# A change to a kernel

A Trainium2 kernel in raw Bass. Each change is traced through the code before it is run; then its result is given, and at the end why.

## The inputs

From the reference program:

~~~python
kernel_name = 'mk_rec_standalone_d1_rec_r8_b27c3e'
~~~

The reference program's inputs, by name, type and shape:

~~~text
r_x: float32 [2048, 256, 32]
r_y: float32 [2048, 256]
r_error0: float32 [2048]
r_gate0: float32 [2048, 8]
L0_rec_We: float32 [32, 24]
L0_rec_Ue: float32 [32, 24]
L0_rec_be: float32 [24]
L0_rec_Wx: float32 [8, 32, 32]
L0_rec_Ws: float32 [8, 32, 32]
L0_rec_bk: float32 [8, 32]
L0_rec_enc_w1: float32 [500, 64]
L0_rec_enc_b1: float32 [64]
L0_rec_enc_w2: float32 [64, 16]
L0_rec_enc_b2: float32 [16]
L0_rec_gate_w: float32 [16, 8]
L0_rec_gate_b: float32 [8]
L0_rec_lstm_wih1: float32 [16, 64]
L0_rec_lstm_whh1: float32 [16, 64]
L0_rec_lstm_b1: float32 [64]
L0_rec_lstm_wih2: float32 [16, 64]
L0_rec_lstm_whh2: float32 [16, 64]
L0_rec_lstm_b2: float32 [64]
~~~

## The kernel

This version passes the check below. Parts that the changes do not touch are left out, as marked.

~~~python
from contextlib import ExitStack
import numpy as np
import concourse.bass as bass
import concourse.mybir as mybir
from concourse.alu_op_type import AluOpType as ALU
FP32, FP16 = mybir.dt.float32, mybir.dt.float16
ACT = mybir.ActivationFunctionType
AX = mybir.AxisListType.X
BATCH, STEPS, D_IN = 2048, 256, 32
MEM, C, S, TRAJ, H, ENC = 20, 8, 32, 24, 16, 64
P = 128
GROUPS = 2
HF, Q = 2, 4
TILES = HF * Q
GB = TILES * P
COLS = HF * P
INP = TRAJ + 1
NS = C * S
PER_TILE = 5
HT = MEM // PER_TILE
HROWS = PER_TILE * INP
WINDOW = 10
LOOPS = (STEPS - 1) // PER_TILE
DEPTH = 3
TABLE = 2 * MEM + 3
PADDED = STEPS + PER_TILE - 1
ZR = Q * TRAJ
ER = Q * INP
Z_AT = COLS
HALF = P // 2
TENSOR_HEAD = 0
ENTRY_ROWS = (slice(0, HALF), slice(HALF, P))
HIST_INC = 16 * Q
CAND_ORDER = (3, 0, 1, 2)
PIECES = ((0, 0), (1, 0), (0, 1))
assert 1 + LOOPS * PER_TILE == STEPS and HT * PER_TILE == MEM
def recurrent_kernel(nc, x_l, y_l, y, error0, gate0, w, ident_c, columns_c, out):
    ctx = ExitStack()
    with ctx:
        def sb(name, shape, dt=FP32):
            return ctx.enter_context(nc.sbuf_tensor(name, shape, dt))
        def ps(name):
            return ctx.enter_context(nc.psum_tensor(name, [P, 512], FP32))
        def sem(name):
            return ctx.enter_context(nc.semaphore(name))
        ident = sb("ident", [P, P])
        columns = sb("columns", [P, 6])
        set_scale = [columns[:, c:c + 1] for c in range(2)]
        err_rows, be_col, enc1_bias, enc2_bias = (columns[:, c:c + 1] for c in range(2, 6))
        ones16 = sb("ones16", [P, P], FP16)
        w_we = sb("w_we", [P, P])
        w_ue = sb("w_ue", [P, P])
        w_x = sb("w_x", [P, NS])
        w_s = sb("w_s", [P, NS])
        cand_bias = sb("cand_bias", [P, HF * NS], FP16)
        cand_bias_low = sb("cand_bias_low", [P, HF * NS], FP16)
        enc1_table = sb("enc1_table", [P, TABLE, 2, ENC], FP16)
        w_hist = sb("w_hist", [P, PER_TILE, HT, 2, ENC], FP16)
        w_now = sb("w_now", [P, 2, P])
        w_enc2 = sb("w_enc2", [P, 2 * H])
        cell_w = [sb(f"cell_w{n}", [P, HF, 4, HALF]) for n in range(2)]
        gate_w = sb("gate_w", [P, TILES * C])
        cell_bias = sb("cell_bias", [P, 2, 4])
        gate_bias_stage = sb("gate_bias_stage", [1, TILES * C])
        gate_bias_low = sb("gate_bias_low", [1, TILES * C], FP16)
        gate_bias = sb("gate_bias", [P, TILES * C], FP16)
        ones = sb("ones", [P, TILES])
        x_sb = sb("x_sb", [P, PER_TILE, GROUPS, COLS])
        y_rows = sb("y_rows", [Q, PER_TILE, GROUPS, COLS])
        ys = sb("ys", [P, BATCH // P, STEPS])
        preds = sb("preds", [P, BATCH // P, STEPS])
        err_ring = sb("err_ring", [P, BATCH // P, WINDOW])
        hist = sb("hist", [P, 2, HT, BATCH], FP16)
        state = sb("state", [P, GROUPS, HF, Q, S])
        state_t = sb("state_t", [P, GROUPS, COLS])
        entry = sb("entry", [P, GROUPS, COLS])
        entry_parts = sb("entry_parts", [P, GROUPS, 2, COLS], FP16)
        a_sb = sb("a_sb", [P, GROUPS, 512])
        cell_in = [sb(f"cell_in{n}", [P, GROUPS, HF, P]) for n in range(2)]
# ... lines 80 to 102 left out
        cand_ps = [ps(f"cand_ps{q}") for q in range(Q)]
        a_ps = [ps(f"a_ps{g}") for g in range(GROUPS)]
        chain = [ps(f"chain{g}") for g in range(GROUPS)]
        s_load, s_biases, s_table, s_zero, s_parts, s_fix, s_prep, s_ready = (
            sem(n) for n in ("s_load", "s_biases", "s_table", "s_zero", "s_parts", "s_fix", "s_prep", "s_ready"))
        s_out, s_ys, s_hist0 = sem("s_out"), sem("s_ys"), sem("s_history_zero")
        s_x = [sem(f"s_x_slot{u}") for u in range(PER_TILE)]
# ... lines 110 to 112 left out
        (q_trps, q_st, q_zps, q_enc, q_predps, q_err, q_eh, q_el, q_aps, q_a, q_inps, q_in,
         q_candps) = (
            sem(f"q_{n}") for n in ("trps", "st", "zps", "enc", "predps", "err", "eh", "el", "aps", "a",
                                    "inps", "in", "candps"))
        q_keptfrom = sem("q_keptfrom")
        q_mulpool = [sem(f"q_mulpool{q}") for q in range(2)]
        q_cand = [sem(f"q_cand{q}") for q in range(Q)]
        q_mul = [sem(f"q_mul{pair}") for pair in range(2)]
        q_cps, q_gates, q_added, q_cell, q_tanhc, q_h = (
            [sem(f"q_{n}{c}") for c in range(2)]
            for n in ("cps", "gates", "added", "cell", "tanhc", "h"))
        (q_hnext, q_logps, q_peak, q_logit, q_exp, q_total, q_recip, q_weighted, q_fresh, q_gate,
         q_errsum, q_theta, q_onetheta, q_kept, q_pred, q_ring, q_predout) = (
            sem(f"q_{n}") for n in ("hnext", "logps", "peak", "logit", "exp", "total", "recip", "weighted",
                                    "fresh", "gate", "errsum", "theta", "onetheta", "kept", "pred",
                                    "ring", "predout"))
        q_out_gate = [sem(f"q_out_gate{c}") for c in range(2)]
        q_in_high = sem("q_in_high")
        q_bias = [sem(f"q_bias{c}") for c in range(2)]
        q_hkept = sem("q_hkept")
        q_sum = [[sem(f"q_sum{hf}_{pair}") for pair in range(2)] for hf in range(HF)]
        block = ctx.enter_context(nc.Block())
        def x_slot(u):
            return (1 + u) % PER_TILE
        def w_slot(u):
            return u % PER_TILE
        def run_phases(eng, phase, turn_start=None, head_slot=None):
            items = [None] * DEPTH
            for p in range(GROUPS):
                items = [(p, p + 1, -1)] + items[:DEPTH - 1]
                phase(items, None)
            with nc.Fori(0, LOOPS, engines=[eng.engine], hint_back_edge=True, head_slot=head_slot) as turn:
                base = eng.snap(turn * (GROUPS * PER_TILE))
                extra = turn_start(turn) if turn_start else None
                items = [(g, eng.snap(base + (g + 1)), -1) for g in reversed(range(GROUPS))]
                for u in range(PER_TILE):
                    for g in range(GROUPS):
                        n = eng.snap(base + (GROUPS * (u + 1) + g + 1))
                        items = [(g, n, u)] + items[:DEPTH - 1]
                        phase(items, extra)
            items = [(g, GROUPS * (STEPS - 1) + g + 1, -1) for g in reversed(range(GROUPS))]
            for p in range(DEPTH - 1):
                items = [None] + items[:DEPTH - 1]
                phase(items, "end")
        def load_by(eng):
            def load(dst, src):
                eng.dma_start(dst, src).then_inc(s_load, 16)
                loads[0] += 16
            return load
# ... lines 162 to 165 left out
        AGENT_ROWS = (high_rows, low_rows)
        @block.sync
        def _(sp):
# ... lines 169 to 179 left out
            for t in range(PER_TILE):
                sp.dma_start(x_sb[:, t, :, :].rearrange("p g b -> p (g b)"), x_l[P * t:P * t + P, :])\
                    .then_inc(s_x[t], 16)
                sp.dma_start(y_rows[0:Q, t, :, :].rearrange("p g b -> p (g b)"), y_l[Q * t:Q * t + Q, :])\
                    .then_inc(s_y[t], 16)
            sp.wait_ge(s_parts, 1)
            sp.dma_start(gate_bias[1:2, :], gate_bias_low[0:1, :]).then_inc(s_fix, 16)
            sp.dma_start(cand_bias[1:P:D_IN, :], cand_bias_low[0:P:D_IN, :]).then_inc(s_fix, 16)
            def history_weights(slot, start):
                sp.dma_start(w_hist[:, slot, :, :, :],
                             enc1_table[:, bass.ds(start, HT, PER_TILE), :, :])\
                    .then_inc(s_wh[slot], 16)
            sp.wait_ge(s_ready, 1)
            history_weights(w_slot(-1), PER_TILE)
            history_weights(0, PER_TILE + 1)
            history_weights(1, PER_TILE + 2)
            def turn_start(turn):
                here = sp.snap((turn % HT) * BATCH)
                after = sp.snap(((turn + 1) % HT) * BATCH)
                table = sp.snap((turn % HT) * PER_TILE)
                ahead_x = sp.snap(turn * (PER_TILE * P))
                ahead_y = sp.snap(turn * (PER_TILE * Q))
                return here, after, table, ahead_x, ahead_y
            def phase(items, extra):
                if items[0] is None:
                    return
                g, n, u = items[0]
                if extra is not None:
                    here, after, table, ahead_x, ahead_y = extra
                    if g == 0:
                        before = items[1][1]
                        start = sp.snap(table + (u + 3 + PER_TILE))
                        x_at = sp.snap(ahead_x + P * (u + PER_TILE))
                        y_at = sp.snap(ahead_y + Q * (u + PER_TILE))
                        sp.wait_ge(q_candps, before)
                        sp.wait_ge(q_err, before)
                        sp.wait_ge(q_aps, before)
                        history_weights((u + 2) % PER_TILE, start)
                        sp.dma_start(x_sb[:, u, :, :].rearrange("p g b -> p (g b)"),
                                     x_l[bass.ds(x_at, P), :]).then_inc(s_x[u], 16)
                        sp.dma_start(y_rows[0:Q, u, :, :].rearrange("p g b -> p (g b)"),
                                     y_l[bass.ds(y_at, Q), :]).then_inc(s_y[u], 16)
                slot = (1 + u) % PER_TILE
                rows = slice(INP * slot, INP * slot + INP)
                if extra is None:
                    at = [GB * g + COLS * q for q in range(Q)]
                else:
                    tile_at = after if u == PER_TILE - 1 else here
                    at = [sp.snap(tile_at + (GB * g + COLS * q)) for q in range(Q)]
                sp.wait_ge(q_el, n)
                sp.wait_ge(q_aps, n)
                dst = hist[rows, :, :, :].rearrange("r a k b -> r a (k b)")
                for q in range(Q):
                    sp.dma_start(dst[:, :, bass.ds(at[q], COLS)], entry_parts[q:ER:Q, g, :, :])\
                        .then_inc(s_hist[g], 16)
# ... lines 235 to 237 left out
            for u in range(PER_TILE):
                sp.wait_ge(s_x[u], 16 * (LOOPS + 1))
                sp.wait_ge(s_y[u], 16 * (LOOPS + 1))
            sp.wait_ge(q_predout, GROUPS * STEPS)
            sp.dma_start(out.rearrange("(n p) t -> p n t", p=P), preds[:, :, :]).then_inc(s_out, 16)
            sp.wait_ge(s_out, 16)
        @block.tensor
        def _(pe):
            pe.wait_ge(s_ready, 1)
            pe.wait_ge(s_fix, 16 * 2)
            def state_transpose(item, hf):
                g, n, u = item
                for pair in range(2):
                    pe.wait_ge(q_sum[hf][pair], n)
                last = nc.tensor.matmul(chain[g][:, P * hf:P * hf + P],
                                        state[:, g, hf, :, :].rearrange("p q s -> p (q s)"),
                                        ident[:, :], is_transpose=True, start=False, stop=True,
                                        skip_group_check=True)
                if hf == HF - 1:
                    last.then_inc(q_trps, 1)
            def prediction_transpose(item):
                g, n, u = item
                pe.wait_ge(q_pred, n)
                pe.wait_ge(q_cand[0], n)
                for hf in range(HF):
                    last = nc.tensor.matmul(cand_ps[0][0:Q, P * hf:P * hf + P],
                                            pred_now[:, g, Q * hf:Q * hf + Q], ident[:, :], is_transpose=True, start=True, stop=True,
                                            skip_group_check=True)
                last.then_inc(q_predps, 1)
            def x_wait(item, extra):
                g, n, u = item
                if g == 0:
                    pe.wait_ge(s_x[x_slot(u)], extra[0][u] if extra else 16)
            def encoded_x(item, extra):
                g, n, u = item
                x_wait(item, extra)
                pe.wait_ge(q_mul[1], n)
                for rows in ENTRY_ROWS:
                    nc.tensor.matmul(chain[g][rows, Z_AT:Z_AT + COLS], w_we[:, rows], x_sb[:, x_slot(u), g, :],
                                     start=True, stop=False, skip_group_check=True)
            def encoded_s(item):
                g, n, u = item
                pe.wait_ge(q_st, n)
                for rows in ENTRY_ROWS:
                    last = nc.tensor.matmul(chain[g][rows, Z_AT:Z_AT + COLS], w_ue[:, rows], state_t[:, g, :],
                                            start=False, stop=True, skip_group_check=True)
                last.then_inc(q_zps, 1)
            def quarter(t, q):
                return t[D_IN * q:D_IN * q + D_IN]
            def candidates_bias(item):
                g, n, u = item
                for q in CAND_ORDER:
                    pe.wait_ge(q_cand[q], n)
                for q in range(Q):
                    rows = slice(D_IN * q, D_IN * q + D_IN)
                    nc.tensor.matmul(cand_ps[q][:, :], ones16[rows, :], cand_bias[rows, :],
                                     start=True, stop=False, skip_group_check=True)
            def candidates_x(item):
                g, n, u = item
                for hf in range(HF):
                    for q in range(Q):
                        rows = slice(D_IN * q, D_IN * q + D_IN)
                        nc.tensor.matmul(cand_ps[q][:, NS * hf:NS * hf + NS],
                                         x_sb[rows, x_slot(u), g, P * hf:P * hf + P], w_x[rows, :],
                                         start=False, stop=False, skip_group_check=True)
            def candidates_s(item):
                g, n, u = item
                for hf in range(HF):
                    for q in range(Q):
                        rows = slice(D_IN * q, D_IN * q + D_IN)
                        last = nc.tensor.matmul(cand_ps[q][:, NS * hf:NS * hf + NS],
                                                state_t[rows, g, P * hf:P * hf + P], w_s[rows, :],
                                                start=False, stop=True, skip_group_check=True)
                last.then_inc(q_candps, 1)
            def history_waits(item, extra):
                g, n, u = item
                if g == 0:
                    pe.wait_ge(s_wh[w_slot(u)], extra[1][u] if extra else 16)
                if extra:
                    pe.wait_ge(s_hist[g], extra[2][u])
            def history(item, kk, first=0, end=len(PIECES)):
                g, n, u = item
                k = HT - 1 - kk
                for t in range(first, end):
                    wp, xp = PIECES[t]
                    for half in range(2):
                        at = GB * g + 512 * half
                        nc.tensor.matmul(a_ps[g][ENC * half:ENC * half + ENC, :],
                                         w_hist[0:HROWS, w_slot(u), kk, wp, :],
                                         hist[0:HROWS, xp, k, at:at + 512],
                                         start=(kk == 0 and t == 0), stop=False, skip_group_check=True)
            def encoder1_now(item):
                g, n, u = item
                pe.wait_ge(q_err, n)
                pe.wait_ge(q_enc, n)
                for p in range(2):
                    for rows in CELL0_OUT:
                        last = nc.tensor.matmul(a_ps[g][rows, COLS * p:COLS * p + COLS], w_now[0:ER, p, rows],
                                                entry[0:ER, g, :], start=False, stop=True,
                                                skip_group_check=True)
                last.then_inc(q_aps, 1)
            def encoder2(item):
                g, n, u = item
                pe.wait_ge(q_a, n)
                for p in range(2):
                    for hf in range(HF):
                        at = AGENT_ROWS[hf].start + 2 * H * p
                        last = nc.tensor.matmul(a_ps[g][at:at + 2 * H, 0:P], w_enc2[:, :],
                                                a_sb[:, g, COLS * p + P * hf:COLS * p + P * hf + P],
                                                start=True, stop=True, skip_group_check=True)
                last.then_inc(q_inps, 1)
            def cell_gates(item, c):
                g, n, u = item
                if c == 0:
                    pe.wait_ge(q_in, n)
                    pe.wait_ge(q_in_high, n)
                else:
                    pe.wait_ge(q_hkept, n)
                    pe.wait_ge(q_h[0], n)
                pe.wait_ge(q_bias[c], n)
                for r in range(4):
                    for hf in range(HF):
                        rows = (CELL0_OUT, CELL1_OUT)[c][hf]
                        last = nc.tensor.matmul(chain[g][rows, P * r:P * r + P], cell_w[c][:, hf, r, :],
                                                cell_in[c][:, g, hf, :], start=False, stop=True,
                                                skip_group_check=True)
                last.then_inc(q_cps[c], 1)
            def logit_bias(item):
                g, n, u = item
                pe.wait_ge(q_out_gate[1], n)
                pe.wait_ge(q_gates[1], n)
                for rows in CELL0_OUT:
                    nc.tensor.matmul(chain[g][rows, 0:TILES * C], ones16[:, rows], gate_bias[:, :],
                                     start=True, stop=False, skip_group_check=True)
            def gate_logits(item):
                g, n, u = item
                pe.wait_ge(q_h[1], n)
                for rows in CELL0_OUT:
                    last = nc.tensor.matmul(chain[g][rows, 0:TILES * C], h_second[:, g, rows], gate_w[:, :],
                                            start=False, stop=True, skip_group_check=True)
                last.then_inc(q_logps, 1)
            def turn_start(turn):
                x_count = [pe.snap(turn * 16 + 16)] * (PER_TILE - 1) + [pe.snap(turn * 16 + 32)]
                w_count = x_count
                entries = [pe.snap(turn * (HIST_INC * PER_TILE) + HIST_INC * (1 + u)) for u in range(PER_TILE)]
                return x_count, w_count, entries
            def phase(items, extra):
                new, cur, old = items
                if cur:
                    history(cur, 2, 0, 2)
                    state_transpose(cur, 0)
                    state_transpose(cur, 1)
                    history(cur, 2, 2, 3)
                    prediction_transpose(cur)
                    encoded_s(cur)
                if new:
                    history_waits(new, extra)
                    history(new, 0, 0, 1)
                if cur:
                    history(cur, 3, 0, 2)
                if old:
                    logit_bias(old)
                    gate_logits(old)
                if cur:
                    history(cur, 3, 2, 3)
                    encoder1_now(cur)
                if new:
                    history(new, 0, 1, 3)
                    history(new, 1, 0, 1)
                if cur:
                    encoder2(cur)
                if new:
                    history(new, 1, 1, 3)
                if cur:
                    cell_gates(cur, 0)
                    candidates_bias(cur)
                    candidates_x(cur)
                    candidates_s(cur)
                if new:
                    encoded_x(new, extra)
                if cur:
                    cell_gates(cur, 1)
            run_phases(pe, phase, turn_start, {pe.engine: TENSOR_HEAD})
        @block.scalar
        def _(act):
            load = load_by(act)
            act.dma_start(enc1_stage, w["encoder"]).then_inc(s_table, 16)
            act.dma_start(gate_bias_stage[:, :], w["gate_b"]).then_inc(s_biases, 16)
            for n in range(2):
# ... lines 427 to 432 left out
            act.dma_start(ys[:, :, :], y.rearrange("(n p) t -> p n t", p=P)).then_inc(s_ys, 16)
            act.wait_ge(s_ready, 1)
            def state_take(item):
                g, n, u = item
                act.wait_ge(q_trps, n)
                nc.scalar.activation(state_t[:, g, :], chain[g][:, 0:COLS], ACT.Copy).then_inc(q_st, 1)
            def encoded(item):
                g, n, u = item
                act.wait_ge(q_zps, n)
                nc.scalar.activation(entry[0:ZR, g, :], chain[g][0:ZR, Z_AT:Z_AT + COLS], ACT.Tanh,
                                     bias=be_col[0:ZR, 0:1]).then_inc(q_enc, 1)
            def entry_high(item):
                g, n, u = item
                act.wait_ge(q_err, n)
                act.wait_ge(q_enc, n)
                nc.scalar.activation(entry_parts[0:ER, g, 0, :], entry[0:ER, g, :], ACT.Copy)\
                    .then_inc(q_eh, 1)
            def encoder1(item):
                g, n, u = item
                act.wait_ge(q_aps, n)
                nc.scalar.activation(a_sb[:, g, :], a_ps[g][:, :], ACT.Relu, bias=enc1_bias[:, 0:1])\
                    .then_inc(q_a, 1)
            def agent_input(item, hf):
                g, n, u = item
                rows = AGENT_ROWS[hf]
                act.wait_ge(q_hnext, n)
                act.wait_ge(q_inps, n)
                nc.scalar.activation(cell_in[0][rows, g, hf, :], a_ps[g][rows, 0:P], ACT.Relu,
                                     bias=enc2_bias[rows, 0:1]).then_inc(q_in, 1)
            def candidates(item, q):
                g, n, u = item
                if q == CAND_ORDER[0]:
                    act.wait_ge(q_candps, n)
                if q // 2 == 1:
                    act.wait_ge(q_mul[1], n)
                else:
                    act.wait_ge(q_mulpool[q], n)
                ins = nc.scalar.activation(cand[:, g, q // 2, :, q % 2, :, :].rearrange("p h s c -> p h (s c)"),
                                           cand_ps[q][:, :].rearrange("p (h k) -> p h k", h=HF), ACT.Tanh)
                ins.then_inc(q_cand[q], 1)
            def bias_of_cell(item, c):
                g, n, u = item
                act.wait_ge(q_out_gate[0] if c else q_enc, n)
                nc.scalar.activation(chain[g][:, :].rearrange("p (r b) -> p r b", r=4),
                                     cell_bias[:, c, :].rearrange("p (r o) -> p r o", o=1).to_broadcast([P, 4, P]),
                                     ACT.Copy).then_inc(q_bias[c], 1)
            def cell_tanhs(item, c):
                g, n, u = item
                act.wait_ge(q_cps[c], n)
                nc.scalar.activation(gates[c][:, g, 1:4, :].rearrange("p r b -> p (r b)"), chain[g][:, P:4 * P],
                                     ACT.Tanh).then_inc(q_gates[c], 1)
            def cell_tanh_out(item, c):
                g, n, u = item
                nc.scalar.activation(gates[c][:, g, 0, :], chain[g][:, 0:P], ACT.Tanh).then_inc(q_out_gate[c], 1)
            def value_tanh(item, c):
                g, n, u = item
                act.wait_ge(q_cell[c], n)
                nc.scalar.activation(tanh_c[c][:, g, :], gates[c][:, g, 4, :], ACT.Tanh, scale=0.5)\
                    .then_inc(q_tanhc[c], 1)
            def keep_hidden(item):
                g, n, u = item
                act.wait_ge(q_h[1], n)
                for hf in range(HF):
                    rows = CELL1_OUT[hf]
                    last = nc.scalar.activation(cell_in[1][rows, g, hf, :], h_second[rows, g, :], ACT.Copy)
                last.then_inc(q_hkept, 1)
            def exponentials(item):
                g, n, u = item
                act.wait_ge(q_logit, n)
                nc.scalar.activation(expd[:, g, :, :], logit[:, g, :, :], ACT.Exp).then_inc(q_exp, 1)
            def phase(items, extra):
                new, cur, old = items
                if cur:
                    candidates(cur, 0)
                    candidates(cur, 1)
                    cell_tanhs(cur, 1)
                if new:
                    state_take(new)
                if cur:
                    cell_tanh_out(cur, 1)
                    value_tanh(cur, 1)
                if new:
                    encoded(new)
                    entry_high(new)
                if cur:
                    candidates(cur, 2)
                    exponentials(cur)
                if new:
                    encoder1(new)
                    bias_of_cell(new, 0)
                    agent_input(new, 0)
                if cur:
                    keep_hidden(cur)
                if new:
                    cell_tanhs(new, 0)
                    cell_tanh_out(new, 0)
                    bias_of_cell(new, 1)
                    value_tanh(new, 0)
                    candidates(new, 3)
            run_phases(act, phase)
        @block.vector
        def _(dve):
            V = nc.vector
            V.memset(err_ring[:, :, :], 0.5).then_inc(s_zero, 1)
            V.memset(ones[:, :], 1.0)
            V.memset(ones16[:, :], 1.0)
            V.memset(gate_bias[:, :], 0.0)
            V.memset(cell_in[0][:, :, :, :], 0.0).then_inc(q_hnext, GROUPS)
            V.memset(cell_in[1][:, :, :, :], 0.0).then_inc(q_hkept, GROUPS)
            V.memset(entry[:, :, :], 0.0)
            V.memset(pred_now[:, :, :], 0.0).then_inc(q_pred, GROUPS)
            V.memset(entry_parts[:, :, :, :], 0.0)
# ... lines 545 to 552 left out
            steps = [1]
            def link(ins):
                steps[0] += 1
                ins.then_inc(s_prep, 1)
                dve.wait_ge(s_prep, steps[0])
# ... lines 558 to 563 left out
            for start in range(0, TABLE, MEM):
                m = min(MEM, TABLE - start)
                link(V.tensor_copy(enc1_table[:, start:start + m, 0, :], enc1_stage[:, 0:m, :]))
                link(V.tensor_tensor(enc1_table[:, start:start + m, 1, :], enc1_stage[:, 0:m, :],
                                     enc1_table[:, start:start + m, 0, :], ALU.subtract))
            dve.wait_ge(s_load, loads[0])
            for hf in range(HF):
                own = cell_w[0][:, hf, :, :]
                link(V.tensor_scalar(own[:, 0:3], own[:, 0:3], set_scale[hf], 0.5, ALU.mult, ALU.mult))
                link(V.tensor_scalar(own[:, 3:4], own[:, 3:4], set_scale[hf], None, ALU.mult))
            for n, scale in ((slice(0, 3), 0.25), (slice(3, 4), 0.5)):
                some = cell_w[1][:, :, n, :]
                link(V.tensor_scalar(some, some, scale, None, ALU.mult))
            link(V.tensor_scalar(cell_bias[:, :, 0:3], cell_bias[:, :, 0:3], 0.5, None, ALU.mult))
            link(V.tensor_scalar(gate_w[:, :], gate_w[:, :], 0.5, None, ALU.mult))
            dve.wait_ge(s_hist0, 1)
            start_rows = hist[:, 0, :, :].rearrange("p k b -> p (k b)")
            link(V.tensor_scalar(start_rows, start_rows, err_rows, None, ALU.add))
            dve.wait_ge(s_y[0], 16)
            first = y_rows[0:Q, 0, :, :].rearrange("p g b -> p (g b)")
            link(V.tensor_scalar(first, first, -1.0, None, ALU.mult))
            for place, before_first in enumerate((q_ring, q_keptfrom, q_mul[1], q_mulpool[0], q_mulpool[1])):
                V.tensor_copy(scratch[:, 0, place:place + 1], ones[:, 0:1]).then_inc(before_first, GROUPS)
            for q in range(Q):
                V.tensor_copy(one_theta[:, 0, q:q + 1], ones[:, 0:1]).then_inc(q_cand[q], 1)
            V.tensor_copy(scratch[:, 1, :], ones[:, :]).then_inc(s_ready, 1)
            def error_sum(item):
                g, n, u = item
                dve.wait_ge(q_ring, n)
                V.tensor_reduce(err_sum[:, g, :], err_ring[:, TILES * g:TILES * g + TILES, :], AX,
                                ALU.add, apply_absolute_value=True).then_inc(q_errsum, 1)
            def thetas(item):
                g, n, u = item
                dve.wait_ge(q_errsum, n)
                V.tensor_scalar(theta[:, g, :], err_sum[:, g, :], 2.5 / WINDOW, 1.0, ALU.mult, ALU.min)\
                    .then_inc(q_theta, 1)
            def error_rows_wait(item, extra):
                g, n, u = item
                if g == 0:
                    dve.wait_ge(s_y[x_slot(u)], extra[0][u] if u >= 0 else 16)
            def errors(item):
                g, n, u = item
                dve.wait_ge(q_predps, n)
                V.tensor_tensor(entry[ZR:ER, g, :], cand_ps[0][0:Q, 0:COLS], y_rows[0:Q, x_slot(u), g, :],
                                ALU.subtract)\
                    .then_inc(q_err, 1)
            def cell_terms(item, c):
                g, n, u = item
                dve.wait_ge(q_gates[c], n)
                V.scalar_tensor_tensor(added[c][:, g, :, :], gates[c][:, g, 1:3, :], 1.0,
                                       gates[c][:, g, 3:5, :], ALU.add, ALU.mult).then_inc(q_added[c], 1)
            def cell_value(item, c):
                g, n, u = item
                dve.wait_ge(q_added[c], n)
                V.scalar_tensor_tensor(gates[c][:, g, 4, :], added[c][:, g, 1, :], 0.5,
                                       added[c][:, g, 0, :], ALU.mult, ALU.add).then_inc(q_cell[c], 1)
            def first_hidden(item, hf):
                g, n, u = item
                rows = CELL0_OUT[hf]
                if hf == 0:
                    dve.wait_ge(q_tanhc[0], n)
                    dve.wait_ge(q_out_gate[0], n)
                last = V.scalar_tensor_tensor(cell_in[1][rows, g, hf, :], gates[0][rows, g, 0, :], 1.0,
                                              tanh_c[0][rows, g, :], ALU.add, ALU.mult)
                if hf == HF - 1:
                    last.then_inc(q_h[0], 1)
            def second_hidden(item):
                g, n, u = item
                dve.wait_ge(q_tanhc[1], n)
                dve.wait_ge(q_out_gate[1], n)
                V.scalar_tensor_tensor(h_second[:, g, :], gates[1][:, g, 0, :], 1.0, tanh_c[1][:, g, :],
                                       ALU.add, ALU.mult).then_inc(q_h[1], 1)
            def agent_input(item, hf):
                g, n, u = item
                rows = AGENT_ROWS[hf]
                dve.wait_ge(q_hnext, n)
                dve.wait_ge(q_inps, n)
                V.tensor_scalar(cell_in[0][rows, g, hf, :], a_ps[g][rows, 0:P], enc2_bias[rows, 0:1], 0.0,
                                ALU.add, ALU.max).then_inc(q_in_high, 1)
            def over_c(t, g):
                return t[:, g, :].rearrange("p (j o) -> p j o", o=1).to_broadcast([P, TILES, C])
            def gate_ps(g):
                return chain[g][:, TILES * C:2 * TILES * C].rearrange("p (j c) -> p j c", c=C)
            def logits_of(g):
                return chain[g][:, 0:TILES * C].rearrange("p (j c) -> p j c", c=C)
            def peaks(item):
                g, n, u = item
                dve.wait_ge(q_logps, n)
                V.tensor_reduce(peak[:, g, :], logits_of(g), AX, ALU.max).then_inc(q_peak, 1)
            def below_peak(item):
                g, n, u = item
                dve.wait_ge(q_peak, n)
                V.tensor_tensor(logit[:, g, :, :], logits_of(g), over_c(peak, g), ALU.subtract)\
                    .then_inc(q_logit, 1)
            def totals(item):
                g, n, u = item
                dve.wait_ge(q_exp, n)
                V.tensor_reduce(total[:, g, :], expd[:, g, :, :], AX, ALU.add).then_inc(q_total, 1)
            def reciprocals(item):
                g, n, u = item
                dve.wait_ge(q_total, n)
                V.reciprocal(recip[:, g, :], total[:, g, :]).then_inc(q_recip, 1)
            def fresh_gate(item):
                g, n, u = item
                dve.wait_ge(q_recip, n)
                dve.wait_ge(q_weighted, n)
                V.tensor_tensor(fresh[:, g, :, :], weighted[:, g, :, :], over_c(recip, g), ALU.mult)\
                    .then_inc(q_fresh, 1)
            def new_gate(item):
                g, n, u = item
                dve.wait_ge(q_fresh, n)
                dve.wait_ge(q_kept, n)
                V.tensor_tensor(gate_ps(g), fresh[:, g, :, :], kept[:, g, :, :], ALU.add)\
                    .then_inc(q_gate, 1)
            def mix(item, pair):
                g, n, u = item
                dve.wait_ge(q_gate, n)
                if pair == 1:
                    dve.wait_ge(q_cand[2], n + 1)
                    dve.wait_ge(q_cand[3], n + 1)
                    over_s = gate_ps(g)[:, Q:2 * Q, :].rearrange("p q (o c) -> p q o c", o=1)\
                        .to_broadcast([P, Q, S, C])
# ... lines 686 to 688 left out
                else:
                    dve.wait_ge(q_cand[0], n + 1)
                    over_s = gate_ps(g)[:, 0:Q:2, :].rearrange("p h (o c) -> p h o c", o=1)\
                        .to_broadcast([P, HF, S, C])
                    V.tensor_tensor(mixed[:, 0, :, 0, :, :], cand[:, g, 0, :, 0, :, :], over_s, ALU.mult)\
                        .then_inc(q_mul[0], 1)
            def mix_sum(item, hf, pair):
                g, n, u = item
                if pair == 1:
                    dve.wait_ge(q_mul[1], n + GROUPS)
                else:
                    for q in range(2):
                        dve.wait_ge(q_mulpool[q], n + GROUPS)
                V.tensor_reduce(state[:, g, hf, 2 * pair:2 * pair + 2, :], mixed[:, pair, hf, :, :, :], AX, ALU.add)\
                    .then_inc(q_sum[hf][pair], 1)
            def prediction(item):
                g, n, u = item
                for hf in range(HF):
                    for pair in range(2):
                        dve.wait_ge(q_sum[hf][pair], n + GROUPS)
                V.tensor_scalar(pred_now[:, g, :].rearrange("p (h q) -> p h q", h=HF), state[:, g, :, :, S - 1],
                                1.0, 0.0, ALU.min, ALU.max).then_inc(q_pred, 1)
            def turn_start(turn):
                return [[dve.snap(turn * 16 + 16)] * (PER_TILE - 1) + [dve.snap(turn * 16 + 32)]]
            def phase(items, extra):
                new, cur, old = items
                if old:
                    totals(old)
                    reciprocals(old)
                    fresh_gate(old)
                    new_gate(old)
                if cur:
                    agent_input(cur, 1)
                if old:
                    mix(old, 1)
                    mix_sum(old, 0, 1)
                if cur:
                    cell_terms(cur, 0)
                    cell_value(cur, 0)
                if old:
                    mix_sum(old, 0, 0)
                if cur:
                    first_hidden(cur, 0)
                    first_hidden(cur, 1)
                if old:
                    mix_sum(old, 1, 0)
                    mix_sum(old, 1, 1)
                    prediction(old)
                if cur:
                    error_sum(cur)
                    cell_terms(cur, 1)
                if new:
                    error_rows_wait(new, extra)
                if cur:
                    cell_value(cur, 1)
                if new:
                    errors(new)
                if cur:
                    second_hidden(cur)
                    thetas(cur)
                    peaks(cur)
                    below_peak(cur)
            run_phases(dve, phase, turn_start)
        @block.gpsimd
        def _(pool):
            G = nc.gpsimd
            G.memset(hist[:, :, :, :].rearrange("p a k b -> p (a k b)").bitcast(FP32), 0.0).then_inc(s_hist0, 1)
            pool.wait_ge(s_ready, 1)
            pool.wait_ge(s_ys, 16)
            def kept_share(item):
                g, n, u = item
                pool.wait_ge(q_theta, n)
                G.tensor_tensor(one_theta[:, g, :], ones[:, :], theta[:, g, :], ALU.subtract)\
                    .then_inc(q_onetheta, 1)
            def kept_gate(item):
                g, n, u = item
                pool.wait_ge(q_onetheta, n)
                pool.wait_ge(q_keptfrom, n)
                G.tensor_tensor(kept[:, g, :, :], gate[:, g, :, :],
                                one_theta[:, g, :].rearrange("p (j o) -> p j o", o=1)
                                .to_broadcast([P, TILES, C]), ALU.mult).then_inc(q_kept, 1)
            def weighted_exponentials(item):
                g, n, u = item
                pool.wait_ge(q_exp, n)
                G.tensor_tensor(weighted[:, g, :, :], expd[:, g, :, :],
                                theta[:, g, :].rearrange("p (j o) -> p j o", o=1)
                                .to_broadcast([P, TILES, C]), ALU.mult).then_inc(q_weighted, 1)
            def gate_in_sbuf(item):
                g, n, u = item
                pool.wait_ge(q_fresh, n)
                pool.wait_ge(q_kept, n)
                G.tensor_tensor(gate[:, g, :, :], fresh[:, g, :, :], kept[:, g, :, :], ALU.add)\
                    .then_inc(q_keptfrom, 1)
            def mix_quarter(item, q):
                g, n, u = item
                pool.wait_ge(q_keptfrom, n + GROUPS)
                pool.wait_ge(q_cand[q], n + 1)
                for hf in range(HF):
                    pool.wait_ge(q_sum[hf][0], n + (GROUPS - 1))
                over_s = gate[:, g, q:Q:2, :].rearrange("p h (o c) -> p h o c", o=1)\
                    .to_broadcast([P, HF, S, C])
                G.tensor_tensor(mixed[:, 0, :, q, :, :], cand[:, g, 0, :, q, :, :], over_s, ALU.mult)\
                    .then_inc(q_mulpool[q], 1)
            def next_hidden(item, other):
                g, n, u = item
                pool.wait_ge(s_ready, 1)
                pool.wait_ge(q_hkept, n + GROUPS)
                if other:
                    pool.wait_ge(q_h[0], n + 1)
                G.tensor_copy(cell_in[0][:, g, :, :], cell_in[1][:, g, :, :]).then_inc(q_hnext, 1)
            def entry_low(item):
                g, n, u = item
                pool.wait_ge(q_eh, n)
                G.tensor_tensor(entry_parts[:, g, 1, :], entry[:, g, :], entry_parts[:, g, 0, :],
                                ALU.subtract).then_inc(q_el, 1)
            def place(item, extra):
                g, n, u = item
                if extra is None:
                    return 0, 1
                if extra == "end":
                    return STEPS - 1, STEPS % WINDOW
                step, odd, even = extra
                after = u + 2
                return step + (u + 1), (odd + after if after < PER_TILE else even + (after - PER_TILE))
            def by_quarter(t):
                return t.rearrange("p (a h l) o -> p a h (l o)", a=2, h=HF)
            def new_error(item, extra):
                g, n, u = item
                tiles = slice(TILES * g, TILES * g + TILES)
                step, ring = place(item, extra)
                pool.wait_ge(q_pred, n + GROUPS)
                pool.wait_ge(q_errsum, n)
                pred = pred_now[:, g, :].rearrange("p (h a l) -> p a h l", h=HF, a=2)
                G.tensor_tensor(by_quarter(err_ring[:, tiles, bass.ds(ring, 1)]), pred,
                                by_quarter(ys[:, tiles, bass.ds(step, 1)]), ALU.subtract).then_inc(q_ring, 1)
            def keep_prediction(item, extra):
                g, n, u = item
                tiles = slice(TILES * g, TILES * g + TILES)
                step, ring = place(item, extra)
                pool.wait_ge(q_pred, n + GROUPS)
                pred = pred_now[:, g, :].rearrange("p (h a l) -> p a h l", h=HF, a=2)
                G.tensor_copy(by_quarter(preds[:, tiles, bass.ds(step, 1)]), pred).then_inc(q_predout, 1)
            def turn_start(turn):
                step = pool.snap(turn * PER_TILE)
                odd = pool.snap((turn % 2) * PER_TILE)
                even = pool.snap((turn + 1) % 2 * PER_TILE)
                return step, odd, even
            def phase(items, extra):
                new, cur, old = items
                if old:
                    gate_in_sbuf(old)
                    mix_quarter(old, 1)
                    mix_quarter(old, 0)
                    next_hidden(old, cur)
                if cur:
                    kept_share(cur)
                    kept_gate(cur)
                if old:
                    new_error(old, extra)
                    keep_prediction(old, extra)
                if new:
                    entry_low(new)
                if cur:
                    weighted_exponentials(cur)
            run_phases(pool, phase, turn_start)
def weights_laid_out(inputs):
    def of(name):
        return np.asarray(inputs["L0_rec_" + name], np.float32)
    def zeros(*shape):
        return np.zeros(shape, np.float32)
    out = dict(we=zeros(P, P), ue=zeros(P, P), wx=zeros(P, NS), ws=zeros(P, NS), bk=zeros(P, HF, NS),
               encoder=zeros(P, MEM, ENC), now=zeros(P, 2, P), enc2=zeros(P, 2 * H), gate_w=zeros(P, 2, HF, 2, C),
# ... lines 861 to 868 left out
        rows = slice(D_IN * q, D_IN * q + D_IN)
# ... lines 870 to 877 left out
        rows = slice(INP * s, INP * s + INP)
# ... lines 879 to 881 left out
        rows = slice(ENC * half, ENC * half + ENC)
        out["enc2"][rows, H * half:H * half + H] = of("enc_w2")
        columns[rows, 4] = of("enc_b1")
    columns[:, 5] = np.tile(of("enc_b2"), P // H)
    order = (3, 0, 1, 2)
    for hf in range(HF):
# ... lines 888 to 896 left out
    out["biases"] = np.tile(biases, (1, 1, TILES)).transpose(2, 1, 0)
    out["gate_b"] = np.tile(of("gate_b"), TILES)[None]
    return {n: a.reshape(a.shape[0], -1) for n, a in out.items()}, columns
def kernel(**inputs):
# ... lines 901 to 904 left out
    def give(name, a):
        a = np.ascontiguousarray(a)
        arrays["in_" + name] = a
        return nc.dram_tensor("in_" + name, a.shape, mybir.dt.from_np(a.dtype), kind="ExternalInput").ap()
# ... lines 909 to 912 left out
    before = np.zeros((PADDED, 2, Q // 2, GROUPS, HF, P), np.float32)
    before[0] = np.transpose(np.asarray(inputs["r_error0"]).reshape(split), (1, 3, 0, 2, 4))
# ... lines 915 to 923 left out
    out = nc.dram_tensor("preds_out", (BATCH, STEPS), FP32, kind="ExternalOutput").ap()
# ... lines 925 to 928 left out
~~~

## The check

Each version is built for the chip and then run in the instruction-level simulator with its race detector on. The run must end, and the outputs must be finite and agree with the reference within bounds. A version can fail by a data race, a semaphore race, a deadlock, NaN or inf, wrong values, a read of memory that it has not written, or a refusal by the build. The simulator fills memory that was never written with NaN and refuses most reads of bytes that still belong to an earlier tile.

## Change 1, to the kernel above

~~~diff
--- before.py
+++ after.py
@@ -31,7 +31,7 @@
 TENSOR_HEAD = 0
 ENTRY_ROWS = (slice(0, HALF), slice(HALF, P))
 HIST_INC = 16 * Q
-CAND_ORDER = (3, 0, 1, 2)
+CAND_ORDER = (2, 3, 1, 0)
 PIECES = ((0, 0), (1, 0), (0, 1))
 assert 1 + LOOPS * PER_TILE == STEPS and HT * PER_TILE == MEM
 def recurrent_kernel(nc, x_l, y_l, y, error0, gate0, w, ident_c, columns_c, out):
@@ -52,6 +52,7 @@
         w_ue = sb("w_ue", [P, P])
         w_x = sb("w_x", [P, NS])
         w_s = sb("w_s", [P, NS])
+        w_x_parts = sb("w_x_parts", [P, 2, NS], FP16)
         cand_bias = sb("cand_bias", [P, HF * NS], FP16)
         cand_bias_low = sb("cand_bias_low", [P, HF * NS], FP16)
         enc1_table = sb("enc1_table", [P, TABLE, 2, ENC], FP16)
@@ -66,6 +67,7 @@
         gate_bias = sb("gate_bias", [P, TILES * C], FP16)
         ones = sb("ones", [P, TILES])
         x_sb = sb("x_sb", [P, PER_TILE, GROUPS, COLS])
+        x_parts = sb("x_parts", [P, GROUPS, 2, COLS], FP16)
         y_rows = sb("y_rows", [Q, PER_TILE, GROUPS, COLS])
         ys = sb("ys", [P, BATCH // P, STEPS])
         preds = sb("preds", [P, BATCH // P, STEPS])
@@ -128,6 +130,7 @@
                                     "ring", "predout"))
         q_out_gate = [sem(f"q_out_gate{c}") for c in range(2)]
         q_in_high = sem("q_in_high")
+        q_xh, q_xl = sem("q_xh"), sem("q_xl")
         q_bias = [sem(f"q_bias{c}") for c in range(2)]
         q_hkept = sem("q_hkept")
         q_sum = [[sem(f"q_sum{hf}_{pair}") for pair in range(2)] for hf in range(HF)]
@@ -258,9 +261,9 @@
             def prediction_transpose(item):
                 g, n, u = item
                 pe.wait_ge(q_pred, n)
-                pe.wait_ge(q_cand[0], n)
+                pe.wait_ge(q_cand[2], n)
                 for hf in range(HF):
-                    last = nc.tensor.matmul(cand_ps[0][0:Q, P * hf:P * hf + P],
+                    last = nc.tensor.matmul(cand_ps[2][0:Q, P * hf:P * hf + P],
                                             pred_now[:, g, Q * hf:Q * hf + Q], ident[:, :], is_transpose=True, start=True, stop=True,
                                             skip_group_check=True)
                 last.then_inc(q_predps, 1)
@@ -294,12 +297,14 @@
                                      start=True, stop=False, skip_group_check=True)
             def candidates_x(item):
                 g, n, u = item
+                pe.wait_ge(q_xl, n)
                 for hf in range(HF):
-                    for q in range(Q):
-                        rows = slice(D_IN * q, D_IN * q + D_IN)
-                        nc.tensor.matmul(cand_ps[q][:, NS * hf:NS * hf + NS],
-                                         x_sb[rows, x_slot(u), g, P * hf:P * hf + P], w_x[rows, :],
-                                         start=False, stop=False, skip_group_check=True)
+                    for wp, xp in PIECES:
+                        for q in range(Q):
+                            rows = slice(D_IN * q, D_IN * q + D_IN)
+                            nc.tensor.matmul(cand_ps[q][:, NS * hf:NS * hf + NS],
+                                             x_parts[rows, g, xp, P * hf:P * hf + P], w_x_parts[rows, wp, :],
+                                             start=False, stop=False, skip_group_check=True)
             def candidates_s(item):
                 g, n, u = item
                 for hf in range(HF):
@@ -384,25 +389,20 @@
             def phase(items, extra):
                 new, cur, old = items
                 if cur:
-                    history(cur, 2, 0, 2)
+                    history(cur, 2, 2, 3)
                     state_transpose(cur, 0)
                     state_transpose(cur, 1)
-                    history(cur, 2, 2, 3)
                     prediction_transpose(cur)
                     encoded_s(cur)
-                if new:
-                    history_waits(new, extra)
-                    history(new, 0, 0, 1)
-                if cur:
-                    history(cur, 3, 0, 2)
+                    history(cur, 3)
                 if old:
                     logit_bias(old)
                     gate_logits(old)
                 if cur:
-                    history(cur, 3, 2, 3)
                     encoder1_now(cur)
                 if new:
-                    history(new, 0, 1, 3)
+                    history_waits(new, extra)
+                    history(new, 0)
                     history(new, 1, 0, 1)
                 if cur:
                     encoder2(cur)
@@ -414,6 +414,7 @@
                     candidates_x(cur)
                     candidates_s(cur)
                 if new:
+                    history(new, 2, 0, 2)
                     encoded_x(new, extra)
                 if cur:
                     cell_gates(cur, 1)
@@ -503,7 +504,7 @@
             def phase(items, extra):
                 new, cur, old = items
                 if cur:
-                    candidates(cur, 0)
+                    candidates(cur, 3)
                     candidates(cur, 1)
                     cell_tanhs(cur, 1)
                 if new:
@@ -515,20 +516,20 @@
                     encoded(new)
                     entry_high(new)
                 if cur:
-                    candidates(cur, 2)
                     exponentials(cur)
                 if new:
                     encoder1(new)
                     bias_of_cell(new, 0)
                     agent_input(new, 0)
                 if cur:
+                    candidates(cur, 0)
                     keep_hidden(cur)
                 if new:
                     cell_tanhs(new, 0)
                     cell_tanh_out(new, 0)
                     bias_of_cell(new, 1)
                     value_tanh(new, 0)
-                    candidates(new, 3)
+                    candidates(new, 2)
             run_phases(act, phase)
         @block.vector
         def _(dve):
@@ -575,6 +576,8 @@
                 some = cell_w[1][:, :, n, :]
                 link(V.tensor_scalar(some, some, scale, None, ALU.mult))
             link(V.tensor_scalar(cell_bias[:, :, 0:3], cell_bias[:, :, 0:3], 0.5, None, ALU.mult))
+            link(V.tensor_copy(w_x_parts[:, 0, :], w_x[:, :]))
+            link(V.tensor_tensor(w_x_parts[:, 1, :], w_x[:, :], w_x_parts[:, 0, :], ALU.subtract))
             link(V.tensor_scalar(gate_w[:, :], gate_w[:, :], 0.5, None, ALU.mult))
             dve.wait_ge(s_hist0, 1)
             start_rows = hist[:, 0, :, :].rearrange("p k b -> p (k b)")
@@ -604,7 +607,7 @@
             def errors(item):
                 g, n, u = item
                 dve.wait_ge(q_predps, n)
-                V.tensor_tensor(entry[ZR:ER, g, :], cand_ps[0][0:Q, 0:COLS], y_rows[0:Q, x_slot(u), g, :],
+                V.tensor_tensor(entry[ZR:ER, g, :], cand_ps[2][0:Q, 0:COLS], y_rows[0:Q, x_slot(u), g, :],
                                 ALU.subtract)\
                     .then_inc(q_err, 1)
             def cell_terms(item, c):
@@ -733,9 +736,11 @@
                 if old:
                     mix_sum(old, 1, 0)
                     mix_sum(old, 1, 1)
+                if cur:
+                    error_sum(cur)
+                if old:
                     prediction(old)
                 if cur:
-                    error_sum(cur)
                     cell_terms(cur, 1)
                 if new:
                     error_rows_wait(new, extra)
@@ -796,6 +801,21 @@
                 if other:
                     pool.wait_ge(q_h[0], n + 1)
                 G.tensor_copy(cell_in[0][:, g, :, :], cell_in[1][:, g, :, :]).then_inc(q_hnext, 1)
+            def x_wait(item, extra):
+                g, n, u = item
+                if g == 0:
+                    pool.wait_ge(s_x[x_slot(u)], extra[3][u] if extra else 16)
+            def x_high(item, other):
+                g, n, u = item
+                pool.wait_ge(s_ready, 1)
+                if other:
+                    pool.wait_ge(q_h[0], n - 1)
+                G.tensor_copy(x_parts[:, g, 0, :], x_sb[:, x_slot(u), g, :]).then_inc(q_xh, 1)
+            def x_low(item):
+                g, n, u = item
+                pool.wait_ge(q_xh, n)
+                G.tensor_tensor(x_parts[:, g, 1, :], x_sb[:, x_slot(u), g, :], x_parts[:, g, 0, :],
+                                ALU.subtract).then_inc(q_xl, 1)
             def entry_low(item):
                 g, n, u = item
                 pool.wait_ge(q_eh, n)
@@ -807,7 +827,7 @@
                     return 0, 1
                 if extra == "end":
                     return STEPS - 1, STEPS % WINDOW
-                step, odd, even = extra
+                step, odd, even, x_count = extra
                 after = u + 2
                 return step + (u + 1), (odd + after if after < PER_TILE else even + (after - PER_TILE))
             def by_quarter(t):
@@ -832,13 +852,20 @@
                 step = pool.snap(turn * PER_TILE)
                 odd = pool.snap((turn % 2) * PER_TILE)
                 even = pool.snap((turn + 1) % 2 * PER_TILE)
-                return step, odd, even
+                x_count = [pool.snap(turn * 16 + 16)] * (PER_TILE - 1) + [pool.snap(turn * 16 + 32)]
+                return step, odd, even, x_count
             def phase(items, extra):
                 new, cur, old = items
+                if new:
+                    x_wait(new, extra)
                 if old:
                     gate_in_sbuf(old)
                     mix_quarter(old, 1)
                     mix_quarter(old, 0)
+                if new:
+                    x_high(new, cur)
+                    x_low(new)
+                if old:
                     next_hidden(old, cur)
                 if cur:
                     kept_share(cur)
~~~

### Trace

1. The diff, in order.
 - `CAND_ORDER` becomes (2, 3, 1, 0).
 - New `w_x_parts` (fp16, 1 KiB per partition) and `x_parts` (fp16, 2 KiB per partition).
 - New semaphores `q_xh`, `q_xl`.
 - `prediction_transpose` and `errors` move from bank `cand_ps[0]` to `cand_ps[2]`, with the wait on `q_cand[2]`.
 - `candidates_x` waits on `q_xl` and runs three fp16 products per quarter.
 - The PE phase regroups `history` pieces and moves `history_waits`.
 - The ACT phase reorders the candidates.
 - DVE prepares `w_x_parts`, and `error_sum` moves ahead of `prediction`.
 - Pool gains `x_wait`, `x_high`, `x_low`, and `extra` grows to four entries.

2. Counting. Each phase raises n by one: `new` is n, `cur` n-1, `old` n-2, and `old` has the same group as `new`. `q_cand[q]` starts at 1, so `>= n` means item n-1 is done. `q_mulpool` and `q_mul[1]` start at 2, so `>= n` means item n-2 is done. `q_h[0]` gets its increments only from `first_hidden`.

3. Is `w_x_parts` written before PE reads it? Both new `link` lines come after `dve.wait_ge(s_load, loads[0])`, and each waits for its own completion. `s_ready` follows, and PE begins with `pe.wait_ge(s_ready, 1)`. The line that loads `w_x` is left out, but the wait counts all loads. DVE writes fp16 into SBUF as for `enc1_table`; both matmul operands are fp16. Closed.

4. Can `x_high(n)` overwrite `x_parts[:, g]` while PE reads it for item n-2? The guard is `pool.wait_ge(q_h[0], n - 1)`. `first_hidden(n-1)` follows `q_tanhc[0]`, then `q_cell[0]`, `q_added[0]`, `q_gates[0]`, and `cell_tanhs` waits `q_cps[0]` for n-1. PE runs `cell_gates(n-1, 0)` one phase after `candidates_x(n-2)`, and the Trainium skill states that matmuls start and complete in program order. The overwrite is ordered. In the prologue n=1 has no `cur` and no earlier reader; n=2 waits for `q_h[0] >= 1`, though its group is untouched.

5. Read after write: `x_low` waits `q_xh, n`, and PE waits `q_xl, n`, which covers both parts. The Pool instructions in the pair use the same partitions, and the semaphore wait is there as well.

6. Do Pool's reads of `x_sb` race with the refill? SP refills slot u at step u after `q_candps >= n-1`. That slot last served item n-1; its `q_candps` comes after the PE wait on `q_xl`, hence after both Pool reads. The refill is ordered, and so is Pool's wait on `s_x` before the next increment.
 - Counts: `x_slot(-1)` = 0 waits 16. Turn 0, u=0..3 uses slots 1..4 at 16. u=4 uses slot 0 at 32, refilled at u=0 of the same turn. A middle turn 20 gives 336 and 352; the last, turn 50, gives 816 and 832, which equals 16*(LOOPS+1) with LOOPS=51. "end" phases have no `new`, so `extra[3]` is never indexed there. `place` unpacks four values, matching `turn_start`.

7. Bank `cand_ps[2]`. Does the transpose for n meet an ACT reader? `candidates(n-1, 2)` now ends the ACT phase whose `new` is n-1, and PE waits `q_cand[2] >= n`. DVE then reads after `q_predps`. Does `candidates_bias(n)` overwrite before that read ends? `encoder1_now(n)` already waited `q_err, n` earlier on PE. Ordered.

8. The other candidate banks. ACT takes item k as 2 at the end of its phase, then 3, 1, and later 0. `q == CAND_ORDER[0]` puts the `q_candps` wait on 2, which is first in that order. Bank 0 is read later now; `candidates_bias(n)` waits all four `q_cand`. Quarters 2 and 3 wait `q_mul[1]`, 0 and 1 wait `q_mulpool`, so the `cand` slots keep their guards. Each bank q receives row tile q only in the fp16 loop, so no two row tiles share a bank in that loop.

9. History accumulation. Item n gets kk=0 all pieces, kk=1 piece 0, kk=1 pieces 1 and 2, kk=2 pieces 0 and 1; next phase kk=2 piece 2, kk=3 all, then `encoder1_now`. Twelve pieces, each once, with `start` only at kk=0, t=0. Could that start hit unread `a_ps[g]` of item n-2? `cell_gates(n-2, 0)` waited `q_in` and `q_in_high` a phase earlier on PE, after both engines had read. `history_waits` still precedes every piece. SP writes item n's rows only after `q_aps, n`, behind all pieces; weights are replaced after `q_aps >= n-1`, in a slot two steps ahead. Ordered.

10. Deadlock. Pool's phase for n: `mix_quarter(n-2, 0)` needs `q_cand[0] >= n-1`, given by ACT in the phase with `new` = n-1, after `agent_input(n-1, 0)`. That needs `next_hidden(n-3)`, an earlier Pool phase.
 - `x_high(n)` needs `first_hidden(n-1)`. DVE first runs `mix_sum(n-2, 0, 0)`, needing both quarters of n-2; these stand ahead of `x_high` on Pool. No cycle.
 - PE `candidates_x(n)` needs `x_low(n)`, which needs only item n-1 work on PE. `candidates_bias(n)` needs `candidates(n-1, 0)`, behind `agent_input(n, 0)`, which needs `encoder2(n)` (already issued) and `next_hidden(n-2)` right after `x_low(n)`. No cycle.
 - `error_sum(n-1)` before `prediction(n-2)`: it needs `new_error(n-3)` in the previous Pool phase, whose `q_pred` and `q_theta` inputs come from the previous DVE phase. Does that Pool phase, now holding `x_high(n-1)`, need `prediction(n-2)`? It needs `q_h[0] >= n-2`, from the previous DVE phase. No cycle. The ring entries touched are of the group of n-1, and `new_error` still waits `q_errsum`.

11. Values. Products high-high, low weight-high x, high weight-low x omit only the low-low term, about 2^-22 relative. The bias start and `candidates_s` are unchanged. Dropping the slot index in `x_parts` is consistent, since one copy per group holds the item under `cur`.

12. Forecast. No fault was found. The riskiest new access is the rewrite of `x_parts` two items later, closed by `pool.wait_ge(q_h[0], n - 1)` with PE order. The remaining doubt is left-out code and the register expression `n - 1`.

Verdict before the run: it passes the check (chance of passing: 88 in 100).

### Result

The version passed the check. It also gave the right result on a Trainium2 chip.

## Why change 1 passed

A near version deadlocked:

~~~text
DeadlockException: Deadlock detected!
simulate(): machine quiescent with 32 timeline(s) still parked — deadlock:
  core 0 I-2161: parked on SemWait { wait: SyncWait { sync_type: semaphore, id: 130, ant_name: Some("q_zps"), wait_mode: sem_ge_imm, wait_value: Some(2), wait_reg: None }, receive_overhead_ns: 8 }
  core 0 I-2735: parked on SemWait { wait: SyncWait { sync_type: semaphore, id: 132, ant_name: Some("q_predps"), wait_mode: sem_ge_imm, wait_value: Some(2), wait_reg: None }, receive_overhead_ns: 7 }
[cut]
~~~

From that version to this one:

~~~diff
--- before.py
+++ after.py
@@ -262,7 +262,7 @@
                 g, n, u = item
                 pe.wait_ge(q_pred, n)
-                pe.wait_ge(q_cand[0], n)
+                pe.wait_ge(q_cand[2], n)
                 for hf in range(HF):
-                    last = nc.tensor.matmul(cand_ps[0][0:Q, P * hf:P * hf + P],
+                    last = nc.tensor.matmul(cand_ps[2][0:Q, P * hf:P * hf + P],
                                             pred_now[:, g, Q * hf:Q * hf + Q], ident[:, :], is_transpose=True, start=True, stop=True,
                                             skip_group_check=True)
@@ -608,5 +608,5 @@
                 g, n, u = item
                 dve.wait_ge(q_predps, n)
-                V.tensor_tensor(entry[ZR:ER, g, :], cand_ps[0][0:Q, 0:COLS], y_rows[0:Q, x_slot(u), g, :],
+                V.tensor_tensor(entry[ZR:ER, g, :], cand_ps[2][0:Q, 0:COLS], y_rows[0:Q, x_slot(u), g, :],
                                 ALU.subtract)\
                     .then_inc(q_err, 1)
~~~

The most fragile place is `prediction_transpose`, which waits for an ACT read before it overwrites a candidate bank. The new ACT phase issues `candidates(new, 2)` last and `candidates(cur, 0)` after `encoder1(new)`. So for item n, quarter 2 of item n-1 was issued in the previous ACT phase. Quarter 0 of item n-1 stands behind `encoder1(n)` in the same phase.

`pe.wait_ge(q_cand[2], n)` therefore needs no ACT work of item n. The near version waits on `q_cand[0]`. There, at n=2, the preset 1 is not enough: `candidates(1, 0)` must run. It is behind `encoded(2)` and `encoder1(2)` on ACT. `encoded(2)` waits for `q_zps`, incremented by `encoded_s(2)`, which follows the parked `prediction_transpose(2)` on PE. `encoder1(2)` also needs `q_aps`, which needs `q_err`, which needs `q_predps` from that same transpose.

The message agrees: one instruction is parked on `q_zps` at 2 (ACT's `encoded`) and another on `q_predps` at 2 (DVE's `errors`). PE's own park, likely on `q_cand[0]` at 2, is in the cut part. `errors` must read bank 2 because the transpose now writes there.

The rule comes from the code: each engine's stream takes its waits in order, so a wait may not need work issued behind its own consumers.

The trace in hindsight. The forecast was right. Step 7 decided it, with "`candidates(n-1, 2)` now ends the ACT phase whose `new` is n-1". It used that fact for data order; step 10 did not walk the same wait as a possible cycle, and step 12 named `x_parts` as riskiest instead.

Step 10 is false in "which needs only item n-1 work on PE": `x_low(n)` also follows `gate_in_sbuf(n-2)` on Pool, whose `q_fresh` needs `gate_logits(n-2)`. PE issues that in the phase with `cur` = n-1, so no cycle follows.

The pass in the simulator and the right result on the chip settle the open doubts of step 12, the expression `n - 1` and the left-out lines, for this version. Step 3 rested partly on the left-out load of `w_x`.

To carry over. When activations are reordered on one engine, recheck each wait on another engine that uses their semaphores: the awaited activation must not stand behind an instruction that needs the waiter's own result.
